# A change to a kernel

A Trainium2 kernel in raw Bass. Each change is traced through the code before it is run; then its result is given, and at the end why.

## The inputs

From the reference program:

~~~python
kernel_name = 'mk_xattn_ffn_d1_seqx_r4_0d4963'
~~~

The reference program's inputs, by name, type and shape:

~~~text
x: float32 [16, 128, 256]
ctx_1024: float32 [16, 128, 256]
L0_xattn_Wq_w: float32 [256, 256]
L0_xattn_Wq_b: float32 [256]
L0_xattn_Wk_w: float32 [256, 256]
L0_xattn_Wk_b: float32 [256]
L0_xattn_Wv_w: float32 [256, 256]
L0_xattn_Wv_b: float32 [256]
L0_xattn_Wo_w: float32 [256, 256]
L0_xattn_Wo_b: float32 [256]
L0_ffn_wqkv: float32 [2, 256, 1536]
L0_ffn_q_scale: float32 [2, 64]
L0_ffn_k_scale: float32 [2, 64]
L0_ffn_wo: float32 [2, 512, 256]
L0_ffn_ln_g: float32 [2, 256]
L0_ffn_ln_b: float32 [2, 256]
L0_ffn_w1: float32 [2, 256, 1364]
L0_ffn_b1: float32 [2, 1364]
L0_ffn_w2: float32 [2, 682, 256]
L0_ffn_b2: float32 [2, 256]
~~~

## The kernel

This version passes the check below. Parts that the changes do not touch are left out, as marked.

~~~python
import concourse.bass as bass
from concourse import mybir
from concourse.alu_op_type import AluOpType as ALU
from contextlib import ExitStack
import numpy as np
B, S, D = 16, 128, 256
P = 128
C2 = D // P
XH, XD = 16, 16
DEPTH, H, HD = 2, 8, 64
INNER = H * HD
C4 = INNER // P
HID = int(D * 4 * 2 / 3)
# ... lines 14 to 16 left out
PAIRS = B // 2
QPB = 4
QPP = 2 * QPB
WQKV = C2 * 3 * INNER
WATT = WQKV + C4 * D
W1N = C2 * NM * P
WFFN = W1N + (MFULL + 1) * D
GT = 4
GROUPS = B // GT
# ... lines 26 to 28 left out
class Step:
# ... lines 30 to 36 left out
    def times(self, k, plus=0):
        return k * self.c + plus if self.j is None else self.j * (2 * k) + (k * self.c + plus)
    def half(self, k, plus=0):
        return k * (self.c // 2) + plus if self.j is None else self.j * k + (k * (self.c // 2) + plus)
    def within(self, lo, hi):
        return self.j is not None or lo <= self.c < hi
class Signals:
    def __init__(self, sem):
# ... lines 45 to 65 left out
        self.ffn_w_made = sem("ffn_w_made")
        self.b1_product = sem("b1_product")
        self.b1_made = sem("b1_made")
# ... lines 69 to 74 stand in the diff
        self.rstd_ready = sem("rstd_ready")
        self.z_ready = sem("z_ready")
        self.zT_ready = sem("zT_ready")
# ... lines 78 to 84 left out
        self.V_ready = sem("V_ready")
# ... lines 86 to 90 left out
        self.QM_ready = sem("QM_ready")
# ... lines 92 to 100 left out
        self.xout_ready = sem("xout_ready")
# ... lines 102 to 119 left out
        self.q_ready = sem("q_ready")
        self.k_ready = sem("k_ready")
        self.v_ready = sem("v_ready")
# ... lines 123 to 126 left out
        self.qk_ab_ready = sem("qk_ab_ready")
# ... lines 128 to 130 left out
        self.v_lo_ready = sem("v_lo_ready")
# ... lines 132 to 141 left out
        self.max_ready = sem("max_ready")
        self.scores_ready = sem("scores_ready")
        self.exp_done = sem("exp_done")
        self.E_ready = sem("E_ready")
        self.p1_ready = sem("p1_ready")
        self.p2_ready = sem("p2_ready")
# ... lines 148 to 164 left out
        self.ffn_out_ready = sem("ffn_out_ready")
        self.y_ffn_ready = sem("y_ffn_ready")
        self.b2_added = sem("b2_added")
def wait(engine, semaphore, value):
    if not (isinstance(value, int) and value <= 0):
        engine.wait_ge(semaphore, value)
# ... lines 171 to 183 left out
def program(nc, x, ctx, wx, bx, bo, watt, scales, rot, wffn, lng, b1, b2, consts, out):
    fp32, f32r, bf16, fp16 = mybir.dt.float32, mybir.dt.float32r, mybir.dt.bfloat16, mybir.dt.float16
# ... lines 186 to 190 left out
    def sem(name):
        return held.enter_context(nc.semaphore(name))
    def f(ap):
        return ap.bitcast(fp32)
# ... lines 195 to 197 left out
    x_all = sb("x_all", [P, B, D])
    y_all = sb("y_all", [P, B, D])
    y_shift = sb("y_shift", [P, B, P])
    att_hi = sb("att_hi", [P, WATT], f32r)
    att_lo = sb("att_lo", [P, WATT], f32r)
# ... lines 203 to 205 left out
    rot_tab = sb("rot_tab", [P, 2, 2, HD])
    rot_scaled = sb("rot_scaled", [P, DEPTH, 2, 2, HD])
    bx_sb = sb("bx_sb", [P, 3, C2])
    bo_sb = sb("bo_sb", [P, D])
    b2_sb = sb("b2_sb", [P, DEPTH, D])
# ... lines 211 to 215 left out
    neg_half = sb("neg_half", [P, H * 2])
# ... lines 217 to 221 left out
    bn2 = sb("bn2", [P, 2, 6])
    mv2 = sb("mv2", [P, 2, 2])
    rstd2 = sb("rstd2", [P, 2])
# ... lines 225 to 236 stand in the diff
    QM_hi = [sx(f"QM_hi{i}", [P, C2, 2, 2, P], f32r) for i in range(2)]
    QM_lo = [sx(f"QM_lo{i}", [P, C2, 2, 2, P], f32r) for i in range(2)]
# ... lines 239 to 279 stand in the diff
        return sb(name, shape, dt, held_f)
    z4 = sf("z4", [P, GT, D])
    zf_hi, zf_lo = (sf(n, [P, C2, GT * P], f32r) for n in ("zf_hi", "zf_lo"))
# ... lines 283 to 286 left out
    bank = [held.enter_context(nc.psum_tensor(f"bank{i}", [P, 512], fp32)) for i in range(8)]
    g = Signals(sem)
    block = held.enter_context(nc.Block())
    def wx_part(t, n, c):
        return t[:, (n * C2 + c) * D:(n * C2 + c + 1) * D]
    def wqkv_part(t, c, n):
        return t[:, c * 3 * INNER + n * INNER:c * 3 * INNER + (n + 1) * INNER]
    def wo_part(t, c):
        return t[:, WQKV + c * D:WQKV + (c + 1) * D]
    def w1_part(t, c, m):
        return t[:, (c * NM + m) * P:(c * NM + m + 1) * P]
    def w2_part(t, m):
        return t[:, W1N + m * D:W1N + (m + 1) * D]
    wx_raw = y_all[:, 8:16, :].rearrange("p b d -> p (b d)")
    def hT(t, c):
        return t[:, c * (P + 1):c * (P + 1) + P]
# ... lines 303 to 308 left out
    FIRST = 1
    TILE0 = [l * B for l in range(DEPTH)]
    GRP0 = [l * GROUPS for l in range(DEPTH)]
    @block.sync
    def _(sp):
# ... lines 314 to 316 left out
        sp.dma_start(ctx_sb[0][:, :, :], ctx_dram[:, 0:2, :]).then_inc(g.ctx0_loaded, 16)
# ... lines 318 to 323 left out
        sp.dma_start(ctx_sb[1][:, :, :], ctx_dram[:, 2:4, :]).then_inc(g.ctx1_loaded, 16)
        sp.dma_start(stage[:, 0:WATT], watt[0]).then_inc(g.watt_loaded, 16)
        with sp.Fori(1, PAIRS // 2) as j:
            for slot in range(2):
                sp.wait_ge(g.cT_ready, j * 2 + (slot - 1))
                sp.dma_start(ctx_sb[slot][:, :, :], ctx_dram[:, bass.ds(j * 4 + 2 * slot, 2), :]
                             ).then_inc((g.ctx0_loaded, g.ctx1_loaded)[slot], 16)
        for l in range(DEPTH):
            sp.wait_ge(g.att_w_made, (l + 1) * PAIRS if l == 0 else PAIRS + GROUPS)
            sp.dma_start(stage[:, 0:WFFN], wffn[l]).then_inc(g.wffn_loaded, 16)
            with sp.Fori(0, B) as t:
                sp.wait_ge(g.y_att_ready, t + (TILE0[l] + 1))
                sp.dma_start(y_shift[1:P, bass.ds(t, 1), :], y_all[0:P - 1, bass.ds(t, 1), P:D]
# ... lines 337 to 341 left out
        with sp.Fori(0, GROUPS) as gr:
            sp.wait_ge(g.y_ffn_ready, gr * 2 + (2 * GRP0[DEPTH - 1] + 2 + FIRST))
# ... lines 344 to 347 left out
    def _(pe):
        def split_product(out_ap, l_hi, l_lo, r_hi, r_lo, first, last):
            nc.tensor.matmul(out_ap, l_hi, r_hi, start=first, stop=False)
            nc.tensor.matmul(out_ap, l_hi, r_lo, start=False, stop=False)
            return nc.tensor.matmul(out_ap, l_lo, r_hi, start=False, stop=last)
# ... lines 353 to 359 left out
        def project_z(h):
            pe.wait_ge(g.z_ready, h.times(1, 1))
            if h.j is None:
# ... lines 363 to 365 left out
            for b in range(2):
                for c in range(C2):
                    last = nc.tensor.transpose(v[:, c, b, :], z_sb[:, b, c * P:(c + 1) * P], ident)
# ... lines 369 to 372 left out
            for b in range(2):
                for c in range(C2):
                    last = nc.tensor.transpose(v[:, c, b, :], ctx_sb[h.slot][:, b, c * P:(c + 1) * P], ident)
            last.then_inc(g.cT_ready, 1)
        def project_qk(h, n, to, t_hi, t_lo):
            v = bank[to][:, :].rearrange("p (o n) -> p o n", o=C2)
            for o in range(C2):
                for c in range(C2):
                    last = split_product(
# ... lines 382 to 384 left out
        def project_q(h):
            if h.j is None and h.c == 0:
                pe.wait_ge(g.wx_lo_made, 4)
            pe.wait_ge(g.zT_lo_ready, h.times(1, 1))
            if h.j is None:
                wait(pe, g.q32_ready, h.c)
            wait(pe, g.xOT_lo_ready, h.times(1, -2))
            project_qk(h, 0, 2, zT_hi, zT_lo).then_inc(g.Q_ready, 1)
        def project_k(h):
            pe.wait_ge(g.cT_lo_ready, h.times(1, 1))
            pe.wait_ge(g.zT_lo_ready, h.times(1, 1))
            project_qk(h, 1, 0, cT_hi, cT_lo).then_inc(g.K_ready, 1)
        def project_v(h):
            pe.wait_ge(g.cT_lo_ready, h.times(1, 1))
            v = bank[1][:, :].rearrange("p (b n) -> p b n", b=2)
            for b in range(2):
                for c in range(C2):
                    last = split_product(v[:, b, :], cT_hi[:, c, b, :], cT_lo[:, c, b, :],
                                         wx_part(ffn_hi, 2, c), wx_part(ffn_lo, 2, c), c == 0, c == C2 - 1)
            last.then_inc(g.V_ready, 1)
# ... lines 405 to 415 left out
        def x_scores(p, q):
            b, r, n = q // QPB, q % QPB, q % 2
            if q == 0:
                pe.wait_ge(g.QM_ready, p.times(1, 1))
                pe.wait_ge(g.K_lo_ready, p.times(1, 1))
            pe.wait_ge(g.xmax_ready, p.times(QPP, q + 1))
            wait(pe, g.xE_ready, p.times(QPP, q - 1))
# ... lines 423 to 429 left out
        def x_weighted(p, q):
            b, r, n = q // QPB, q % QPB, q % 4
            if q == 0:
                pe.wait_ge(g.V_lo_ready, p.times(1, 1))
            if r == 0:
                wait(pe, g.xO_ready, p.times(2, b))
            pe.wait_ge(g.xp2_ready, p.times(QPP, q + 1))
            v = bank[7][:, 0:XH * (XD + 1)].rearrange("p (h n) -> p h n", h=XH)
            for c in range(C2):
                for e in range(2):
                    h, i = c * 8 + 2 * r + e, 2 * c + e
                    nc.tensor.matmul(v[:, h, :], x_p1[n][:, i, :], V_hi[p.slot][:, b, h, :], start=True, stop=False)
                    nc.tensor.matmul(v[:, h, :], x_p1[n][:, i, :], V_lo[p.slot][:, b, h, :], start=False, stop=False)
                    last = nc.tensor.matmul(v[:, h, :], x_p2[n][:, i, :], V_hi[p.slot][:, b, h, :], start=False, stop=True)
            last.then_inc(g.xPV_ready, 1)
        def x_transpose_o(t, h):
            pe.wait_ge(g.xO_ready, t.times(2, 2))
            if h is not None:
# ... lines 448 to 455 left out
        def x_output(t, h):
            pe.wait_ge(g.xOT_lo_ready, t.times(1, 1))
            if h is not None:
# ... lines 459 to 462 left out
            for b in range(2):
                for c in range(C2):
                    last = split_product(v[:, b, :], xOT_hi[:, c, b, :], xOT_lo[:, c, b, :],
                                         wx_part(ffn_hi, 3, c), wx_part(ffn_lo, 3, c), c == 0, c == C2 - 1)
            last.then_inc(g.xout_ready, 1)
# ... lines 468 to 470 left out
        def x_step(p):
            head, tail = p + 1, p + (-1)
            heads, tails = head.within(0, PAIRS), tail.within(0, PAIRS)
# ... lines 474 to 487 stand in the diff
                    if q == 0:
                        project_z(head)
# ... lines 490 to 495 left out
                if tails:
                    if q == 4:
# ... lines 498 to 503 stand in the diff
            if a.within(0, 1) and a.j is None:
                wait(pe, g.y_ffn_ready, t0 // B * 2 * GROUPS + FIRST)
                wait(pe, g.x_ready, PAIRS)
            if a.j is None:
                wait(pe, g.hT_lo_ready, t0 + a.c)
            wait(pe, g.y_att_ready, a.times(1, t0 - SKEW))
# ... lines 510 to 528 stand in the diff
            if h == 1:
                pe.wait_ge(g.qk_lo_ready, t.times(2, 2 * t0 + h))
            v = bank[3][:, :].rearrange("p (n j t) -> p n j t", n=2, j=2)
# ... lines 532 to 543 left out
            last = nc.tensor.matmul(bank[4][:, :], ident_bf[:, :], causal[:, :, :], start=False, stop=True,
                                    skip_group_check=True)
            last.then_inc(g.guess_ready, 1)
# ... lines 547 to 552 stand in the diff
                last = scores_less_max(v[:, j, :, :], kh[:, j, :], kl[:, j, :], qh[:, j, :, :], ql[:, j, :, :],
                                       nm[t.slot][h][:, 2 * j:2 * j + 2])
            last.then_inc(g.scores_ready, 1)
        def att_weighted(t, t0, h):
            if h == 0:
                pe.wait_ge(g.v_lo_ready, t.times(1, t0 + 1))
            pe.wait_ge(g.p2_ready, t.times(2, 2 * t0 + h + 1))
            wait(pe, g.O_ready, t.times(2, 2 * t0 + h))
            v = bank[6][:, 0:4 * (HD + 1)].rearrange("p (h n) -> p h n", h=4)
            for i in range(4):
                vh, vl = v_hi[t.slot][:, 4 * h + i, :], v_lo[t.slot][:, 4 * h + i, :]
                nc.tensor.matmul(v[:, i, :], p1[h][:, i, :], vh, start=True, stop=False)
                nc.tensor.matmul(v[:, i, :], p1[h][:, i, :], vl, start=False, stop=False)
                last = nc.tensor.matmul(v[:, i, :], p2[h][:, i, :], vh, start=False, stop=True)
            last.then_inc(g.PV_ready, 1)
# ... lines 568 to 576 left out
        def att_output(t, t0):
            pe.wait_ge(g.OT_lo_ready, t.times(1, t0 + 1))
            for c in range(C4):
                last = split_product(bank[7][:, 0:D], OT_hi[:, c, :], OT_lo[:, c, :],
                                     wo_part(att_hi, c), wo_part(att_lo, c), c == 0, c == C4 - 1)
            last.then_inc(g.att_out_ready, 1)
        def att_step(t0):
            def body(i):
                a, b, c, d = i + 2, i + 1, i, i + (-1)
# ... lines 586 to 608 stand in the diff
                    att_guess(b, t0, 0)
                    att_transpose_qk(b, t0, 1)
                if on(a + 1):
# ... lines 612 to 630 left out
        def ffn_up(gr, m):
# ... lines 632 to 636 left out
            for k in range(2 if m < MFULL else 1):
                for c in range(C2):
                    w = [w1_part(t, c, 2 * m + k) for t in (ffn_hi, ffn_lo)]
                    last = split_product(bank[a + k][:, :], w[0], w[1], zf_hi[:, c, :], zf_lo[:, c, :], c == 0, c == C2 - 1)
            last.then_inc(g.h_ready, 1)
        def ffn_down(gr):
            wait(pe, g.y_ffn_ready, gr * 2 + FIRST)
            for i in range(2):
                for t in range(2):
                    for m in range(MFULL + 1):
# ... lines 647 to 650 left out
                        last = split_product(bank[6 + i][:, t * D:(t + 1) * D], u_hi[rows, m, cols], u_lo[rows, m, cols],
                                             w2_part(ffn_hi, m)[rows, :], w2_part(ffn_lo, m)[rows, :], m == 0, m == MFULL)
                last.then_inc(g.ffn_out_ready, 1)
        for l in range(DEPTH):
            t0, g0 = TILE0[l], GRP0[l]
# ... lines 656 to 674 left out
    def _(act):
# ... lines 676 to 678 left out
        for n in range(4):
            cols = slice(n * 2 * D, (n + 1) * 2 * D)
            copy(ffn_hi[:, cols], wx_raw[:, cols]).then_inc(g.wx_hi_made, 1)
        act.wait_ge(g.vectors_loaded, 7 * 16)
        def x_exp(p, q):
            n = q % 4
            act.wait_ge(g.xscores_ready, p.times(QPP, q + 1))
            wait(act, g.xp2_ready, p.times(QPP, q - 3))
            nc.scalar.activation(x_E[n].rearrange("p i t -> p (i t)"), bank[5 + q % 2][:, :], ACT.Exp,
                                 scale=float(XD) ** -0.5).then_inc(g.xE_ready, 1)
            act.wait_ge(g.xE_ready, p.times(QPP, q + 1))
            wait(act, g.xPV_ready, p.times(QPP, q - 3))
            copy(x_p1[n][:, :, :], x_E[n]).then_inc(g.xp1_ready, 1)
        def x_step(p):
            head, tail = p + 1, p + (-1)
            heads, tails, here = head.within(0, PAIRS), tail.within(0, PAIRS), p.within(0, PAIRS)
            for q in range(QPP):
                if heads and q == 1:
                    act.wait_ge(g.zT_ready, head.times(1, 1))
                    wait(act, g.Q_ready, head.times(1))
                    copy(zT_hi[:, :, :, :].rearrange("p c b t -> p (c b t)"), bank[0][:, :]).then_inc(g.zT_hi_ready, 1)
                    act.wait_ge(g.cT_ready, head.times(1, 1))
                    wait(act, g.V_ready, head.times(1))
                    copy(cT_hi[:, :, :, :].rearrange("p c b t -> p (c b t)"), bank[1][:, :]).then_inc(g.cT_hi_ready, 1)
                if heads and q in (3, 4):
# ... lines 704 to 709 left out
                    for c in range(C2):
                        last = nc.scalar.activation((q32, k32)[n][:, c, :, :].rearrange("p b t -> p (b t)"),
                                                    bank[(2, 0)[n]][:, c * D:(c + 1) * D], ACT.Identity,
                                                    bias=bx_sb[:, n, c:c + 1])
                    last.then_inc((g.q32_ready, g.k32_ready)[n], 1)
                if tails and q == 5:
                    act.wait_ge(g.xOT_ready, tail.times(1, 1))
                    wait(act, g.xout_ready, tail.times(1))
                    for c in range(C2):
                        last = nc.scalar.activation(xOT_hi[:, c, :, :].rearrange("p b t -> p (b t)"),
                                                    bank[2][:, c * D:(c + 1) * D], ACT.Identity, bias=bx_sb[:, 2, c:c + 1])
                    last.then_inc(g.xOT_hi_ready, 1)
                if heads and q == 6:
                    act.wait_ge(g.V_ready, head.times(1, 1))
                    wait(act, g.xPV_ready, head.times(QPP, -QPP))
                    copy(V_hi[head.slot][:, :, :, 0:XD].rearrange("p b h n -> p (b h) n"),
                         bank[1][:, :].rearrange("p (h n) -> p h n", n=XD)).then_inc(g.V_hi_ready, 1)
                if here:
                    x_exp(p, q)
        run_steps(act, x_step, -1, PAIRS, 2, PAIRS - 3)
# ... lines 730 to 732 left out
        def att_hT(a, t0):
            act.wait_ge(g.yT_ready, a.times(1, t0 + 1))
            wait(act, g.v_ready, a.times(1, t0 - 1))
            copy(hT_out(hT_hi[a.slot]), bank[7][:, 0:D].rearrange("p (c t) -> p c t", c=C2)).then_inc(g.hT_hi_ready, 1)
        def att_squares(a, t0, n):
            act.wait_ge((g.q_ready, g.k_ready)[n], a.times(1, t0 + 1))
            wait(act, g.sums_done, a.times(2, 2 * t0 + n - 1))
            nc.scalar.activation(squares[:, n, :], bank[n][:, :], ACT.Square).then_inc(g.squares_ready, 1)
        def att_v(a, t0):
            act.wait_ge(g.v_ready, a.times(1, t0 + 1))
            wait(act, g.PV_ready, a.times(2, 2 * t0 - 2))
            copy(v_hi[a.slot][:, :, 0:HD], bank[2][:, :].rearrange("p (h n) -> p h n", h=H)).then_inc(g.v_hi_ready, 1)
        def att_qk_hi(t, t0, h):
# ... lines 746 to 748 left out
            for e in range(2):
                rows = slice(64 * e, 64 * e + 64)
                copy(qm_hi[t.slot][h][rows, :, e, :], v[rows, 0, :, :])
            copy(k_hi[t.slot][h][:, :, :], v[:, 1, :, :]).then_inc(g.qk_hi_ready, 1)
        def att_qk_bf(t, t0, h):
            wait(act, g.guess_ready, t.times(2, 2 * t0 + h))
            act.wait_ge(g.qk_hi_ready, t.times(2, 2 * t0 + h + 1))
            copy(qm_bf[:, :, :, :], f(qm_hi[t.slot][h][:, :, :, :]))
            copy(k_bf[:, :, :], f(k_hi[t.slot][h][:, :, :])).then_inc(g.qk_bf_ready, 1)
        def att_exp(t, t0, h):
            act.wait_ge(g.scores_ready, t.times(2, 2 * t0 + h + 1))
            wait(act, g.p2_ready, t.times(2, 2 * t0 + h - 1))
            nc.scalar.activation(E[h][:, :, :].rearrange("p i t -> p (i t)"), bank[5][:, :], ACT.Exp).then_inc(g.exp_done, 1)
# ... lines 762 to 765 left out
        def att_oT(t, t0):
            act.wait_ge(g.OT_ready, t.times(1, t0 + 1))
            wait(act, g.att_out_ready, t.times(1, t0))
            copy(OT_hi[:, :, :].rearrange("p c t -> p (c t)"), bank[7][:, :]).then_inc(g.OT_hi_ready, 1)
        def att_step(t0):
            def body(i):
                a, b, c, d = i + 2, i + 1, i, i + (-1)
                on = lambda t: t.within(0, B)
                if on(c):
# ... lines 775 to 785 stand in the diff
                if on(d):
# ... lines 787 to 798 stand in the diff
                    y_copy(a + 2, t0)
            return body
        def ffn_hT(gr):
# ... lines 802 to 816 left out
        def ffn_u_hi(gr, m):
            act.wait_ge(g.u_ready, gr * (MFULL + 1) + (m + 1))
            if m == 0:
                wait(act, g.ffn_out_ready, gr * 2 + FIRST)
            rows = slice(0, P if m < MFULL else 64)
            copy(u_hi[rows, m, :], u32[m % 2][rows, :]).then_inc(g.u_hi_ready, 1)
        def ffn_group(gr, l):
            for m in range(MFULL + 1):
                ffn_gelu(gr, m, l)
                if m > 0:
                    ffn_u_hi(gr, m - 1)
# ... lines 828 to 834 stand in the diff
            act.wait_ge(g.y_att_ready, t0 + B)
            act.wait_ge(g.b1_made, l + 1)
# ... lines 837 to 842 left out
    def _(dve):
# ... lines 844 to 849 left out
        for i in range(2):
            nc.vector.memset(V_hi[i][:, :, :, XD:XD + 1], 1.0).then_inc((g.y_ffn_ready, g.ffn_out_ready)[i], FIRST)
# ... lines 852 to 855 left out
        def ln_stats(h):
            if h.j is None and h.c < 2:
# ... lines 858 to 866 left out
        def ln_apply(h):
            dve.wait_ge(g.rstd_ready, h.times(1, 1))
            wait(dve, g.zT_ready, h.times(1))
            for b in range(2):
                last = nc.vector.tensor_scalar(z_sb[:, b, :], x_all[:, bass.ds(h.times(2, b), 1), :].squeeze(1),
# ... lines 872 to 879 left out
        def x_max(p, q):
            n = q % 2
            dve.wait_ge(g.xguess_ready, p.times(QPP, q + 1))
            wait(dve, g.xscores_ready, p.times(QPP, q - 1))
            nc.vector.tensor_reduce(x_nm[n][:, :], bank[3 + n][:, :].rearrange("p (i t) -> p i t", i=4), AX.X,
                                    ALU.max, negate=True).then_inc(g.xmax_ready, 1)
        def x_p2_part(p, q):
            n = q % 4
            dve.wait_ge(g.xp1_ready, p.times(QPP, q + 1))
            wait(dve, g.xPV_ready, p.times(QPP, q - 3))
            sub(x_p2[n][:, :, :], x_E[n], x_p1[n][:, :, :]).then_inc(g.xp2_ready, 1)
        def x_normalise(p, b):
            dve.wait_ge(g.xPV_ready, p.times(QPP, QPB * (b + 1)))
            v = bank[7][:, 0:XH * (XD + 1)].rearrange("p (h n) -> p h n", h=XH)
            wait(dve, g.xO_ready, p.times(2, b))
            nc.vector.reciprocal(x_rinv[:, :], v[:, :, XD:XD + 1].squeeze(2)).then_inc(g.xrinv_ready, 1)
            dve.wait_ge(g.xrinv_ready, p.times(2, b + 1))
            wait(dve, g.xOT_ready, p.times(1))
            nc.vector.tensor_tensor(x_O[:, b, :].rearrange("p (h n) -> p h n", h=XH), v[:, :, 0:XD],
                                    broadcast(x_rinv[:, :].unsqueeze(2), [P, XH, XD]), ALU.mult).then_inc(g.xO_ready, 1)
        def x_oT_low(t):
            dve.wait_ge(g.xOT_hi_ready, t.times(1, 1))
            wait(dve, g.xout_ready, t.times(1))
            for c in range(C2):
                last = nc.vector.scalar_tensor_tensor(
                    xOT_lo[:, c, :, :].rearrange("p b t -> p (b t)"), bank[2][:, c * D:(c + 1) * D], bx_sb[:, 2, c:c + 1],
                    f(xOT_hi[:, c, :, :]).rearrange("p b t -> p (b t)"), ALU.add, ALU.subtract)
            last.then_inc(g.xOT_lo_ready, 1)
        def x_residual(t):
            dve.wait_ge(g.xout_ready, t.times(1, 1))
# ... lines 910 to 931 left out
        for n in range(4):
            dve.wait_ge(g.wx_hi_made, n + 1)
            cols = slice(n * 2 * D, (n + 1) * 2 * D)
# ... lines 935 to 939 left out
        def x_step(p):
            head, tail = p + 1, p + (-1)
            heads, tails, here = head.within(0, PAIRS), tail.within(0, PAIRS), p.within(0, PAIRS)
            for q in range(QPP):
                if q < QPP - 1 and here:
                    x_max(p, q + 1)
                if q == QPP - 1 and heads:
                    x_max(head, 0)
                if q == 0 and tails:
                    x_p2_part(tail, QPP - 1)
                if q > 0 and here:
                    x_p2_part(p, q - 1)
# ... lines 952 to 958 stand in the diff
                if heads and q in (3, 4):
                    n = q - 3
                    dve.wait_ge((g.q32_ready, g.k32_ready)[n], head.times(1, 1))
                    wait(dve, g.xscores_ready, head.times(QPP, -QPP))
                    src, dst = (q32, k32)[n], (Q_hi, K_hi)[n][head.slot]
# ... lines 964 to 969 stand in the diff
                    ln_apply(head + 1)
                if heads and q == 6:
                    dve.wait_ge(g.V_hi_ready, head.times(1, 1))
                    wait(dve, g.xPV_ready, head.times(QPP, -QPP))
# ... lines 974 to 981 stand in the diff
        def att_hT(a, t0):
            dve.wait_ge(g.hT_hi_ready, a.times(1, t0 + 1))
            wait(dve, g.v_ready, a.times(1, t0 - 1))
            sub(hT_out(hT_lo[a.slot]), bank[7][:, 0:D].rearrange("p (c t) -> p c t", c=C2),
                f(hT_out(hT_hi[a.slot]))).then_inc(g.hT_lo_ready, 1)
        def att_rotate(a, t0, l, n):
            wait(dve, g.qk_sum, a.times(2, 2 * t0 + n - 1))
            v = bank[n][:, :].rearrange("p (h u d) -> p h u d", h=H, u=2)
            tab = rot_scaled[:, l, n, :, :].rearrange("p f (u d) -> p f u d", u=2)
            nc.vector.tensor_tensor(qk_a[:, n, :].rearrange("p (h d) -> p h d", h=H),
                                    bank[n][:, :].rearrange("p (h d) -> p h d", h=H),
                                    broadcast(rot_scaled[:, l, n, 0, :].unsqueeze(1), [P, H, HD]), ALU.mult)
            last = nc.vector.tensor_tensor(qk_b[:, n, :].rearrange("p (h u d) -> p h u d", h=H, u=2), v[:, :, ::-1, :],
                                           broadcast(tab[:, 1, :, :].unsqueeze(1), [P, H, 2, HD // 2]), ALU.mult)
            last.then_inc(g.qk_ab_ready, 1)
        def att_sums(a, t0, n):
            dve.wait_ge(g.squares_ready, a.times(2, 2 * t0 + n + 1))
            wait(dve, g.rnorm_ready, a.times(2, 2 * t0 + n - 1))
            nc.vector.tensor_reduce(ss[:, n, :], squares[:, n, :].rearrange("p (h d) -> p h d", h=H), AX.X,
                                    ALU.add).then_inc(g.sums_done, 1)
        def att_v(a, t0):
            dve.wait_ge(g.v_hi_ready, a.times(1, t0 + 1))
            sub(v_lo[a.slot][:, :, 0:HD], bank[2][:, :].rearrange("p (h n) -> p h n", h=H),
                v_hi[a.slot][:, :, 0:HD]).then_inc(g.v_lo_ready, 1)
        def att_qk_lo(t, t0, h):
            dve.wait_ge(g.qk_hi_ready, t.times(2, 2 * t0 + h + 1))
            v = bank[3][:, :].rearrange("p (n j t) -> p n j t", n=2, j=2)
            for e in range(2):
                rows = slice(64 * e, 64 * e + 64)
                sub(qm_lo[t.slot][h][rows, :, e, :], v[rows, 0, :, :], f(qm_hi[t.slot][h][rows, :, e, :]))
            sub(k_lo[t.slot][h][:, :, :], v[:, 1, :, :], f(k_hi[t.slot][h][:, :, :])).then_inc(g.qk_lo_ready, 1)
# ... lines 1013 to 1016 left out
        def att_p2(t, t0, h):
            dve.wait_ge(g.p1_ready, t.times(2, 2 * t0 + h + 1))
            sub(p2[h][:, :, :], E[h][:, :, :], p1[h][:, :, :]).then_inc(g.p2_ready, 1)
        def att_normalise(t, t0, h):
            dve.wait_ge(g.PV_ready, t.times(2, 2 * t0 + h + 1))
            v = bank[6][:, 0:4 * (HD + 1)].rearrange("p (h n) -> p h n", h=4)
            nc.vector.reciprocal(rinv[:, h, :], v[:, :, HD:HD + 1].squeeze(2)).then_inc(g.rinv_ready, 1)
            dve.wait_ge(g.rinv_ready, t.times(2, 2 * t0 + h + 1))
            wait(dve, g.OT_ready, t.times(1, t0))
            nc.vector.tensor_tensor(O[:, 4 * h * HD:4 * (h + 1) * HD].rearrange("p (h n) -> p h n", h=4), v[:, :, 0:HD],
                                    broadcast(rinv[:, h, :].unsqueeze(2), [P, 4, HD]), ALU.mult).then_inc(g.O_ready, 1)
        def att_oT(t, t0):
            dve.wait_ge(g.OT_hi_ready, t.times(1, t0 + 1))
            wait(dve, g.att_out_ready, t.times(1, t0))
            sub(OT_lo[:, :, :].rearrange("p c t -> p (c t)"), bank[7][:, :],
                f(OT_hi[:, :, :]).rearrange("p c t -> p (c t)")).then_inc(g.OT_lo_ready, 1)
        def att_residual(t, t0):
            dve.wait_ge(g.att_out_ready, t.times(1, t0 + 1))
            y = y_all[:, bass.ds(t.times(1), 1), :].squeeze(1)
            nc.vector.tensor_tensor(y, bank[7][:, 0:D], y, ALU.add).then_inc(g.y_att_ready, 1)
        def att_step(t0, l):
            def body(i):
                a, b, c, d = i + 2, i + 1, i, i + (-1)
# ... lines 1040 to 1069 stand in the diff
        def ffn_stats(gr, n, l):
            dve.wait_ge(g.y_shifted, gr * (16 * GT) + 16 * GT)
            wait_apart(dve, g.fz_ready, gr, g.wait_carried)
            for t in range(GT):
                nc.vector.bn_stats(bn[:, t, 0, :], y_all[:, bass.ds(n * GT + t, 1), 0:P].squeeze(1))
                last = nc.vector.bn_stats(bn[:, t, 1, :], y_shift[:, bass.ds(n * GT + t, 1), :].squeeze(1))
# ... lines 1076 to 1080 left out
        def ffn_normalise(gr, n):
            dve.wait_ge(g.frstd_ready, gr + 1)
            wait(dve, g.fzT_ready, gr * 2)
            for t in range(GT):
                nc.vector.tensor_scalar(z4[:, t, 0:P], y_all[:, bass.ds(n * GT + t, 1), 0:P].squeeze(1),
                                        mv[:, t, 0:1], rstd[:, t:t + 1], ALU.subtract, ALU.mult)
                last = nc.vector.tensor_scalar(z4[:, t, P:D], y_shift[:, bass.ds(n * GT + t, 1), :].squeeze(1),
# ... lines 1088 to 1102 left out
        def ffn_u_lo(gr, m):
            dve.wait_ge(g.u_hi_ready, gr * (MFULL + 1) + (m + 1))
            if m == 0:
                wait(dve, g.ffn_out_ready, gr * 2 + FIRST)
            rows = slice(0, P if m < MFULL else 64)
            sub(u_lo[rows, m, :], u32[m % 2][rows, :], f(u_hi[rows, m, :])).then_inc(g.u_lo_ready, 1)
        def ffn_residual(gr, n):
            dve.wait_ge(g.b2_added, gr + 1)
            for i in range(2):
                dve.wait_ge(g.ffn_out_ready, gr * 2 + (i + 1 + FIRST))
# ... lines 1113 to 1119 left out
                    ffn_u_lo(gr, m - 1)
            ffn_u_lo(gr, MFULL)
        for l in range(DEPTH):
# ... lines 1123 to 1142 stand in the diff
            step = att_step(t0, l)
            step(Step(-SKEW))
            step(Step(-2))
# ... lines 1146 to 1166 left out
    def _(pool):
# ... lines 1168 to 1189 left out
        def x_step(p):
            head, tail = p + 1, p + (-1)
            heads, tails, here = head.within(0, PAIRS), tail.within(0, PAIRS), p.within(0, PAIRS)
            if (p + (-2)).within(0, PAIRS):
                ln_power(p + (-2), rstd2[:, 0:2], mv2[:, :, 1:2].squeeze(2), g.var2_ready, g.eps2_added, g.rstd2_ready)
            if here:
                pool.wait_ge(g.z_ready, p.times(1, 1))
                pair = tiles_of(x_all, p.times(2), 2)
                nc.gpsimd.tensor_tensor(pair, pair, broadcast(bo_sb[:, :].unsqueeze(1), [P, 2, D]), ALU.add).then_inc(g.bo_added, 1)
            if (head + 1).within(1, PAIRS):
                ln_power(head + 1, rstd[:, 0:2], mv[:, 0:2, 1:2].squeeze(2), g.var_ready, g.eps_added, g.rstd_ready)
            if heads:
                n = head.slot
                pool.wait_ge(g.Q_hi_ready, head.times(1, 1))
                nc.gpsimd.tensor_tensor(q_lo[:, :, :, :], q32[:, :, :, :], f(Q_hi[n][:, :, :, :]), ALU.subtract).then_inc(g.q_lo_ready, 1)
# ... lines 1205 to 1209 left out
                nc.gpsimd.tensor_tensor(K_lo[n][:, :, :, :], k32[:, :, :, :], f(K_hi[n][:, :, :, :]), ALU.subtract).then_inc(g.K_lo_ready, 1)
                wait_apart(pool, g.q_lo_ready, head.times(1, 1), g.wait_carried)
                masked(QM_lo[n], q_lo[:, :, :, :], 0)
# ... lines 1213 to 1218 stand in the diff
        def att_rnorm(a, t0, n):
            wait_apart(pool, g.sums_done, a.times(2, 2 * t0 + n + 1), g.wait_carried)
            nc.gpsimd.tensor_scalar(ss[:, n, :], ss[:, n, :], NORM_FLOOR2, 1.0, ALU.max, ALU.mult).then_inc(g.ss_ready, 1)
            pool.wait_ge(g.ss_ready, a.times(2, 2 * t0 + n + 1))
            wait(pool, g.qk_ready, a.times(2, 2 * t0 + n - 1))
            nc.gpsimd.tensor_tensor(rnorm[:, n, :], ss[:, n, :], neg_half[:, 0:H], ALU.pow).then_inc(g.rnorm_ready, 1)
        def att_qk_sum(a, t0, n):
            pool.wait_ge(g.qk_ab_ready, a.times(2, 2 * t0 + n + 1))
            wait(pool, g.qkT_ready, a.times(2, 2 * t0 - 2))
            nc.gpsimd.tensor_tensor(qk[a.slot][:, n, :], qk_a[:, n, :], qk_b[:, n, :], ALU.add).then_inc(g.qk_sum, 1)
        def att_qk_scale(a, t0, n):
            pool.wait_ge(g.qk_sum, a.times(2, 2 * t0 + n + 1))
            pool.wait_ge(g.rnorm_ready, a.times(2, 2 * t0 + n + 1))
            v = qk[a.slot][:, n, :].rearrange("p (h d) -> p h d", h=H)
            nc.gpsimd.tensor_tensor(v, v, broadcast(rnorm[:, n, :].unsqueeze(2), [P, H, HD]), ALU.mult).then_inc(g.qk_ready, 1)
        def att_mask(t, t0, h):
            wait_apart(pool, g.exp_done, t.times(2, 2 * t0 + h + 1), g.wait_carried)
            nc.gpsimd.affine_select(out=E[h][:, :, :], in_=E[h][:, :, :], compare_op=ALU.is_ge, fill=0.0, base=0,
                                    pattern=[[0, 4], [1, P]], channel_multiplier=-1).then_inc(g.E_ready, 1)
        def att_step(t0):
            def body(i):
                a, c, d = i + 2, i, i + (-1)
# ... lines 1241 to 1259 stand in the diff
            nc.gpsimd.tensor_scalar(rstd[:, :], mv[:, :, 1:2].squeeze(2), LN_EPS, 1.0, ALU.add, ALU.mult).then_inc(g.feps_added, 1)
            pool.wait_ge(g.feps_added, gr + 1)
            nc.gpsimd.tensor_tensor(rstd[:, :], rstd[:, :], neg_half[:, 0:GT], ALU.pow).then_inc(g.frstd_ready, 1)
        def ffn_bias(gr, n, l):
            pool.wait_ge(g.fz_ready, gr + 1)
            y = tiles_of(y_all, n * GT, GT)
            last = nc.gpsimd.tensor_tensor(y, y, broadcast(b2_sb[:, l, :].unsqueeze(1), [P, GT, D]), ALU.add)
# ... lines 1267 to 1271 left out
        for l in range(DEPTH):
            t0, g0 = TILE0[l], GRP0[l]
# ... lines 1274 to 1279 left out
            with pool.Fori(0, GROUPS - 1) as j:
                ffn_power(j + (g0 + 1))
                ffn_bias(j + g0, j, l)
                if l + 1 < DEPTH:
# ... lines 1284 to 1286 left out
                    split_weights(att_hi, att_lo, j * n, n, g.att_w_hi, g.att_w_made, j + (PAIRS + 1))
            ffn_bias(g0 + GROUPS - 1, GROUPS - 1, l)
            if l + 1 < DEPTH:
                split_weights(att_hi, att_lo, (GROUPS - 1) * n, n, g.att_w_hi, g.att_w_made, PAIRS + GROUPS)
    held.close()
def constants():
    half = np.arange(0, HD, 2, dtype=np.float32)
    inv_freq = (1.0 / 10000.0 ** (half / HD)).astype(np.float32)
    t = np.arange(S, dtype=np.float32)
    freqs = np.concatenate([t[:, None] * inv_freq[None, :]] * 2, axis=-1).astype(np.float32)
    base = (half + np.float32(0.4 * HD)) / np.float32(1.4 * HD)
# ... lines 1298 to 1300 left out
    sign = np.concatenate([-np.ones(HD // 2), np.ones(HD // 2)]).astype(np.float32)
# ... lines 1302 to 1309 left out
def kernel(**inputs):
# ... lines 1311 to 1331 left out
    def padded(w):
        out = np.zeros(((MFULL + 1) * P, D), w.dtype)
        out[:HID] = w
        return out
    wffn = np.stack([np.concatenate([rows_to_partitions(chunked(a["L0_ffn_w1"][l]).reshape(D, NM * P)),
# ... lines 1337 to 1339 left out
    scales = np.stack([np.stack([a[n], np.roll(a[n], HD // 2, axis=1)], 1) for n in ("L0_ffn_q_scale", "L0_ffn_k_scale")], 1)
# ... lines 1341 to 1348 left out
    args.append(nc.dram_tensor("out_0", (B, S, D), mybir.dt.float32, kind="ExternalOutput").ap())
# ... lines 1350 to 1352 left out
~~~

## The check

Each version is built for the chip and then run in the instruction-level simulator with its race detector on. The run must end, and the outputs must be finite and agree with the reference within bounds. A version can fail by a data race, a semaphore race, a deadlock, NaN or inf, wrong values, a read of memory that it has not written, or a refusal by the build. The simulator fills memory that was never written with NaN and refuses most reads of bytes that still belong to an earlier tile.

## Change 1, to the kernel above

~~~diff
--- before.py
+++ after.py
@@ -69,6 +69,8 @@
         self.w1_scaled = sem("w1_scaled")
         self.zeros_a = sem("zeros_a")
         self.zeros_made = sem("zeros_made")
+        self.qm_zeros_made = sem("qm_zeros_made")
+        self.shift_zero = sem("shift_zero")
         self.bn_done = sem("bn_done")
         self.var_ready = sem("var_ready")
         self.eps_added = sem("eps_added")
@@ -225,12 +227,6 @@
     held_x = ExitStack()
     def sx(name, shape, dt=fp32):
         return sb(name, shape, dt, held_x)
-    ctx_sb = [sx(f"ctx_sb{i}", [P, 2, D]) for i in range(2)]
-    z_sb = sx("z_sb", [P, 2, D])
-    zT_hi, zT_lo = (sx(n, [P, C2, 2, P], f32r) for n in ("zT_hi", "zT_lo"))
-    cT_hi, cT_lo = (sx(n, [P, C2, 2, P], f32r) for n in ("cT_hi", "cT_lo"))
-    q32, k32 = sx("q32", [P, C2, 2, P]), sx("k32", [P, C2, 2, P])
-    q_lo = sx("q_lo", [P, C2, 2, P])
     Q_hi = [sx(f"Q_hi{i}", [P, C2, 2, P], f32r) for i in range(2)]
     K_hi = [sx(f"K_hi{i}", [P, C2, 2, P], f32r) for i in range(2)]
     K_lo = [sx(f"K_lo{i}", [P, C2, 2, P], f32r) for i in range(2)]
@@ -239,41 +235,47 @@
     KM_hi = [sx(f"KM_hi{i}", [P, C2, 2, 2, P], f32r) for i in range(2)]
     V_hi = [sx(f"V_hi{i}", [P, 2, XH, XD + 1], fp16) for i in range(2)]
     V_lo = [sx(f"V_lo{i}", [P, 2, XH, XD + 1], fp16) for i in range(2)]
+    xOT_hi, xOT_lo = (sx(n, [P, C2, 2, P], f32r) for n in ("xOT_hi", "xOT_lo"))
     x_nm = [sx(f"x_nm{i}", [P, 4], bf16) for i in range(2)]
     x_E = [y_shift[:, 4 * i:4 * i + 4, :] for i in range(4)]
     x_p1 = [sx(f"x_p1{i}", [P, 4, P], fp16) for i in range(4)]
-    x_p2 = [sx(f"x_p2{i}", [P, 4, P], fp16) for i in range(4)]
     x_rinv = sx("x_rinv", [P, XH])
     x_O = sx("x_O", [P, 2, D])
-    xOT_hi, xOT_lo = (sx(n, [P, C2, 2, P], f32r) for n in ("xOT_hi", "xOT_lo"))
+    ctx_sb = [sx(f"ctx_sb{i}", [P, 2, D]) for i in range(2)]
+    z_sb = sx("z_sb", [P, 2, D])
+    zT_hi, zT_lo = (sx(n, [P, C2, 2, P], f32r) for n in ("zT_hi", "zT_lo"))
+    cT_hi, cT_lo = (sx(n, [P, C2, 2, P], f32r) for n in ("cT_hi", "cT_lo"))
+    q32, k32 = sx("q32", [P, C2, 2, P]), sx("k32", [P, C2, 2, P])
+    q_lo = sx("q_lo", [P, C2, 2, P])
+    x_p2 = [sx(f"x_p2{i}", [P, 4, P], fp16) for i in range(4)]
     held_x.close()
     held_a = ExitStack()
     def sa(name, shape, dt=fp32):
         return sb(name, shape, dt, held_a)
     y_tile = [sa(f"y_tile{i}", [P, D]) for i in range(2)]
-    hT_hi = [sa(f"hT_hi{i}", [P, 2 * (P + 2)], f32r) for i in range(2)]
-    hT_lo = [sa(f"hT_lo{i}", [P, 2 * (P + 2)], f32r) for i in range(2)]
     squares = sa("squares", [P, 2, INNER])
     ss = sa("ss", [P, 2, H])
     rnorm = sa("rnorm", [P, 2, H])
     qk_a = sa("qk_a", [P, 2, INNER])
     qk_b = sa("qk_b", [P, 2, INNER])
     qk = [sa(f"qk{i}", [P, 2, INNER]) for i in range(2)]
-    qm_hi = [[sa(f"qm_hi{i}{h}", [P, 2, 2, P], f32r) for h in range(2)] for i in range(2)]
-    qm_lo = [[sa(f"qm_lo{i}{h}", [P, 2, 2, P], f32r) for h in range(2)] for i in range(2)]
     k_hi = [[sa(f"k_hi{i}{h}", [P, 2, P], f32r) for h in range(2)] for i in range(2)]
     k_lo = [[sa(f"k_lo{i}{h}", [P, 2, P], f32r) for h in range(2)] for i in range(2)]
     qm_bf = sa("qm_bf", [P, 2, 2, P], bf16)
     k_bf = sa("k_bf", [P, 2, P], bf16)
     nm = [[sa(f"nm{i}{h}", [P, 4], bf16) for h in range(2)] for i in range(2)]
-    v_hi = [sa(f"v_hi{i}", [P, H, HD + 1], fp16) for i in range(2)]
-    v_lo = [sa(f"v_lo{i}", [P, H, HD + 1], fp16) for i in range(2)]
     E = [sa(f"E{h}", [P, 4, P]) for h in range(2)]
     p1 = [sa(f"p1{h}", [P, 4, P], fp16) for h in range(2)]
     p2 = [sa(f"p2{h}", [P, 4, P], fp16) for h in range(2)]
     rinv = sa("rinv", [P, 2, 4])
     O = sa("O", [P, INNER])
     OT_hi, OT_lo = (sa(n, [P, C4, P], f32r) for n in ("OT_hi", "OT_lo"))
+    v_hi = [sa(f"v_hi{i}", [P, H, HD + 1], fp16) for i in range(2)]
+    v_lo = [sa(f"v_lo{i}", [P, H, HD + 1], fp16) for i in range(2)]
+    hT_hi = [sa(f"hT_hi{i}", [P, 2 * (P + 2)], f32r) for i in range(2)]
+    hT_lo = [sa(f"hT_lo{i}", [P, 2 * (P + 2)], f32r) for i in range(2)]
+    qm_hi = [[sa(f"qm_hi{i}{h}", [P, 2, 2, P], f32r) for h in range(2)] for i in range(2)]
+    qm_lo = [[sa(f"qm_lo{i}{h}", [P, 2, 2, P], f32r) for h in range(2)] for i in range(2)]
     held_a.close()
     held_f = ExitStack()
     def sf(name, shape, dt=fp32):
@@ -474,14 +476,14 @@
             here = p.within(0, PAIRS)
             hh = head if heads else None
             for q in range(QPP):
+                if q < 2 and tails:
+                    x_weighted(tail, QPP - 2 + q)
+                if q in (3, 4, 5, 7) and here:
+                    x_weighted(p, q - 2)
                 if q < QPP - 1 and here:
                     x_guess(p, q + 1)
                 if q == QPP - 1 and heads:
                     x_guess(head, 0)
-                if q < 2 and tails:
-                    x_weighted(tail, QPP - 2 + q)
-                if q >= 2 and here:
-                    x_weighted(p, q - 2)
                 if here:
                     x_scores(p, q)
                 if heads:
@@ -498,6 +500,8 @@
                         x_transpose_o(tail, hh)
                     if q == 6:
                         x_output(tail, hh)
+                if q in (2, 6) and here:
+                    x_weighted(p, q - 2)
         run_steps(pe, x_step, -1, PAIRS, 2, PAIRS - 3)
         def att_transpose_y(a, t0):
             pe.wait_ge(g.y_tile_ready, a.times(1, t0 + 1))
@@ -510,19 +514,21 @@
             for c in range(C2):
                 last = nc.tensor.transpose(bank[7][:, c * P:(c + 1) * P], y_tile[a.slot][:, c * P:(c + 1) * P], ident)
             last.then_inc(g.yT_ready, 1)
-        def att_qkv(a, t0, n):
+        def project(a, n):
+            for c in range(C2):
+                last = split_product(bank[n][:, :], hT(hT_hi[a.slot], c), hT(hT_lo[a.slot], c),
+                                     wqkv_part(att_hi, c, n), wqkv_part(att_lo, c, n), c == 0, c == C2 - 1)
+            return last
+        def att_qk(a, t0, n):
             if n == 0:
                 pe.wait_ge(g.hT_lo_ready, a.times(1, t0 + 1))
                 if a.j is None and a.c == 0:
                     pe.wait_ge(g.att_w_made, PAIRS if t0 == 0 else PAIRS + GROUPS)
-            if n < 2:
-                wait(pe, g.qk_ab_ready, a.times(2, 2 * t0 + n - 1))
-            else:
-                wait(pe, g.v_lo_ready, a.times(1, t0))
-            for c in range(C2):
-                last = split_product(bank[n][:, :], hT(hT_hi[a.slot], c), hT(hT_lo[a.slot], c),
-                                     wqkv_part(att_hi, c, n), wqkv_part(att_lo, c, n), c == 0, c == C2 - 1)
-            last.then_inc((g.q_ready, g.k_ready, g.v_ready)[n], 1)
+            wait(pe, g.qk_ab_ready, a.times(2, 2 * t0 + n - 1))
+            project(a, n).then_inc((g.q_ready, g.k_ready)[n], 1)
+        def att_v(b, t0):
+            wait(pe, g.v_lo_ready, b.times(1, t0))
+            project(b, 2).then_inc(g.v_ready, 1)
         def att_transpose_qk(t, t0, h):
             if h == 0:
                 pe.wait_ge(g.qk_ready, t.times(2, 2 * t0 + 2))
@@ -547,6 +553,7 @@
         def att_scores(t, t0, h):
             pe.wait_ge(g.qk_lo_ready, t.times(2, 2 * t0 + h + 1))
             pe.wait_ge(g.max_ready, t.times(2, 2 * t0 + h + 1))
+            wait(pe, g.exp_done, t.times(2, 2 * t0 + h))
             v = bank[5][:, :].rearrange("p (j e t) -> p j e t", j=2, e=2)
             kh, kl, qh, ql = (x[t.slot][h] for x in (k_hi, k_lo, qm_hi, qm_lo))
             for j in range(2):
@@ -586,23 +593,23 @@
                 on = lambda t: t.within(0, B)
                 if on(c):
                     att_scores(c, t0, 0)
-                if on(a):
-                    att_qkv(a, t0, 0)
+                if on(d):
+                    att_weighted(d, t0, 1)
+                if on(b):
+                    att_v(b, t0)
                 if on(c):
                     att_guess(c, t0, 1)
                 if on(a):
-                    att_qkv(a, t0, 1)
+                    att_qk(a, t0, 0)
+                    att_qk(a, t0, 1)
                 if on(c):
-                    att_weighted(c, t0, 0)
                     att_scores(c, t0, 1)
                 if on(d):
                     att_transpose_o(d, t0)
                 if on(b):
                     att_transpose_qk(b, t0, 0)
-                if on(a):
-                    att_qkv(a, t0, 2)
                 if on(c):
-                    att_weighted(c, t0, 1)
+                    att_weighted(c, t0, 0)
                 if on(d):
                     att_output(d, t0)
                 if on(b):
@@ -775,11 +782,12 @@
                     att_qk_hi(c, t0, 1)
                     att_qk_bf(c, t0, 1)
                     att_exp(c, t0, 0)
-                if on(a):
-                    att_squares(a, t0, 0)
+                if on(b):
+                    att_v(b, t0)
                 if on(c):
                     att_p1(c, t0, 0)
                 if on(a):
+                    att_squares(a, t0, 0)
                     att_squares(a, t0, 1)
                 if on(c):
                     att_exp(c, t0, 1)
@@ -787,12 +795,9 @@
                     att_oT(d, t0)
                 if on(b):
                     att_qk_hi(b, t0, 0)
+                    att_qk_bf(b, t0, 0)
                 if on(c):
                     att_p1(c, t0, 1)
-                if on(b):
-                    att_qk_bf(b, t0, 0)
-                if on(a):
-                    att_v(a, t0)
                 if on(a + 1):
                     att_hT(a + 1, t0)
                 if on(a + 2):
@@ -828,7 +833,9 @@
             ffn_u_hi(gr, MFULL)
         for l in range(DEPTH):
             t0, g0 = TILE0[l], GRP0[l]
-            act.wait_ge(g.zeros_made, l + 1)
+            if l == 0:
+                act.wait_ge(g.zeros_made, 1)
+                act.wait_ge(g.qm_zeros_made, 1)
             act.wait_ge(*((g.y_ready, PAIRS) if l == 0 else (g.y_ffn_ready, 2 * GRP0[l] + FIRST)))
             y_copy(Step(0), t0)
             run_steps(act, att_step(t0), -SKEW, B, 2, B - 5)
@@ -952,7 +959,7 @@
                 if heads and q == 1:
                     x_low(head, zT_lo, zT_hi, bank[0][:, :], g.zT_hi_ready, g.zT_lo_ready, g.Q_ready)
                     x_low(head, cT_lo, cT_hi, bank[1][:, :], g.cT_hi_ready, g.cT_lo_ready, g.V_ready)
-                if tails and q == 2:
+                if tails and q == 1:
                     x_normalise(tail, 1)
                 if (p + (-2)).within(0, PAIRS) and q == 2:
                     y_first(p + (-2))
@@ -964,6 +971,8 @@
                     copy(flat(dst), flat(src)).then_inc((g.Q_hi_ready, g.K_hi_ready)[n], 1)
                 if (head + 1).within(1, PAIRS) and q == 2:
                     ln_stats(head + 1)
+                if here and q == 5:
+                    x_normalise(p, 0)
                 if tails and q == 5:
                     x_oT_low(tail)
                 if (head + 1).within(1, PAIRS) and q == 5:
@@ -974,8 +983,6 @@
                     sub(V_lo[head.slot][:, :, :, 0:XD].rearrange("p b h n -> p (b h) n"),
                         bank[1][:, :].rearrange("p (h n) -> p h n", n=XD),
                         V_hi[head.slot][:, :, :, 0:XD].rearrange("p b h n -> p (b h) n")).then_inc(g.V_lo_ready, 1)
-                if here and q == 6:
-                    x_normalise(p, 0)
                 if tails and q == 7:
                     x_residual(tail)
         run_steps(dve, x_step, -1, PAIRS + 1, 2, PAIRS - 3)
@@ -1040,30 +1047,31 @@
                 on = lambda t: t.within(0, B)
                 if on(c):
                     att_qk_lo(c, t0, 1)
+                if on(d):
+                    att_normalise(d, t0, 1)
+                if on(b):
+                    att_v(b, t0)
+                if on(c):
                     att_max(c, t0, 1)
+                    att_p2(c, t0, 0)
                 if on(a):
                     att_sums(a, t0, 0)
                     att_rotate(a, t0, l, 0)
-                if on(c):
-                    att_p2(c, t0, 0)
+                    att_sums(a, t0, 1)
+                if on(d):
+                    att_oT(d, t0)
+                if on(b):
+                    att_qk_lo(b, t0, 0)
                 if on(a):
-                    att_sums(a, t0, 1)
                     att_rotate(a, t0, l, 1)
                 if on(c):
                     att_normalise(c, t0, 0)
                 if on(d):
-                    att_oT(d, t0)
-                if on(b):
-                    att_qk_lo(b, t0, 0)
-                if on(c):
-                    att_p2(c, t0, 1)
-                    att_normalise(c, t0, 1)
-                if on(a):
-                    att_v(a, t0)
-                if on(d):
                     att_residual(d, t0)
                 if on(b):
                     att_max(b, t0, 0)
+                if on(c):
+                    att_p2(c, t0, 1)
                 if on(a + 1):
                     att_hT(a + 1, t0)
             return body
@@ -1123,20 +1131,16 @@
             t0, g0 = TILE0[l], GRP0[l]
             if l > 0:
                 dve.wait_ge(g.y_ffn_ready, 2 * GRP0[l] + FIRST)
-                dve.wait_ge(g.ffn_out_ready, 2 * GRP0[l] + FIRST)
-            for i in range(2):
-                for t in (hT_hi, hT_lo):
-                    nc.vector.memset(f(t[i][:, P + 1:P + 2]), 0.0)
-                for h in range(2):
-                    for t in (qm_hi, qm_lo):
-                        nc.vector.memset(f(t[i][h][64:P, :, 0, :]), 0.0)
-                        nc.vector.memset(f(t[i][h][0:64, :, 1, :]), 0.0)
-                nc.vector.memset(v_hi[i][:, :, HD:HD + 1], 1.0)
-                last = nc.vector.memset(v_lo[i][:, :, HD:HD + 1], 0.0)
-            if l == 0:
-                last = nc.vector.memset(y_shift[0:1, :, :], 0.0)
-            last.then_inc(g.zeros_made, 1)
-            dve.wait_ge(g.zeros_made, l + 1)
+            else:
+                dve.wait_ge(g.xout_ready, PAIRS)
+                for i in range(2):
+                    for t in (hT_hi, hT_lo):
+                        nc.vector.memset(f(t[i][:, P + 1:P + 2]), 0.0)
+                    nc.vector.memset(v_hi[i][:, :, HD:HD + 1], 1.0)
+                    last = nc.vector.memset(v_lo[i][:, :, HD:HD + 1], 0.0)
+                last.then_inc(g.zeros_made, 1)
+                nc.vector.memset(y_shift[0:1, :, :], 0.0).then_inc(g.shift_zero, 1)
+                dve.wait_ge(g.shift_zero, 1)
             if l == 0:
                 dve.wait_ge(g.y_ready, PAIRS)
                 dve.wait_ge(g.rot_scaled_made, 1)
@@ -1213,6 +1217,14 @@
                 masked(QM_lo[n], q_lo[:, :, :, :], 1).then_inc(g.QM_ready, 1)
             if here:
                 split_weights(att_hi, att_lo, p.times(WATT // PAIRS), WATT // PAIRS, g.att_w_hi, g.att_w_made, p.times(1, 1))
+            if p.j is None and p.c == PAIRS - 1:
+                pool.wait_ge(g.V_ready, PAIRS)
+                pool.wait_ge(g.QM_ready, PAIRS)
+                for t in (qm_hi, qm_lo):
+                    for i in range(2):
+                        for h in range(2):
+                            last = nc.gpsimd.memset(f(t[i][h][:, :, :, :]), 0.0)
+                last.then_inc(g.qm_zeros_made, 1)
         x_step(Step(-1))
         pool.wait_ge(g.watt_loaded, 16)
         run_steps(pool, x_step, 0, PAIRS + 1, 2, PAIRS - 3)
@@ -1241,19 +1253,19 @@
                 on = lambda t: t.within(0, B)
                 if on(c):
                     att_mask(c, t0, 0)
+                if on(a):
+                    att_rnorm(a, t0, 0)
+                    att_qk_sum(a, t0, 0)
+                    att_rnorm(a, t0, 1)
+                    att_qk_scale(a, t0, 0)
+                if on(c):
+                    att_mask(c, t0, 1)
+                if on(a):
+                    att_qk_sum(a, t0, 1)
+                    att_qk_scale(a, t0, 1)
                 if on(d):
                     n = WFFN // B
                     split_weights(ffn_hi, ffn_lo, d.times(n), n, g.ffn_w_hi, g.ffn_w_made, d.times(1, t0 + 1))
-                if on(a):
-                    att_rnorm(a, t0, 0)
-                    att_qk_sum(a, t0, 0)
-                if on(c):
-                    att_mask(c, t0, 1)
-                if on(a):
-                    att_rnorm(a, t0, 1)
-                    att_qk_scale(a, t0, 0)
-                    att_qk_sum(a, t0, 1)
-                    att_qk_scale(a, t0, 1)
             return body
         def ffn_power(gr):
             wait_apart(pool, g.fvar_ready, gr + 1, g.wait_carried)
~~~

### Trace

1. Diff, in order.
- Signals: `qm_zeros_made` and `shift_zero` are added.
- `held_x` is reordered: `ctx_sb`, `z_sb`, `zT`, `cT`, `q32`, `k32`, `q_lo`, `x_p2` go last and `xOT` moves earlier.
- `held_a` is reordered: `v_hi/lo`, `hT_hi/lo`, `qm_hi/lo` go last.
- PE `x_step`: `x_weighted` is moved (bank 7).
- PE attention: `att_qkv` is split into `att_qk` (banks 0, 1) and `att_v(b)` (bank 2). `att_scores` gains an `exp_done` wait (bank 5). `att_weighted(d,1)` moves one trip later (bank 6).
- ACT and DVE `att_step` are reordered to match. `x_normalise` is moved in DVE `x_step`.
- Zeroing: once instead of per layer, with `qm` zeroed by Pool.
- Pool `att_step` is reordered.

2. Layout, bytes per partition.
- x: Q_hi, K_hi, K_lo end at 12288; QM_hi 20480; QM_lo 28672; KM_hi 36864; V_hi 39040; V_lo 41216; xOT 45312; x_nm 45328; x_p1 49424; x_rinv 49488; x_O 51536; ctx_sb 55632; z_sb 57680; zT 61776; cT 65872; q32/k32 69968; q_lo 72016; x_p2 76112.
- a: y_tile 2048; squares 6144; ss/rnorm 6272; qk_a 10368; qk_b 14464; qk 22656; k_hi 26752; k_lo 30848; qm_bf, k_bf, nm 32416; E 36512; p1, p2 40608; rinv 40640; O 42688; OT 46784; v 50944; hT 55104; qm 71488.
- If both phases start at one base, `qm` (55104–71488) lies over the end of ctx_sb[1], z_sb, zT, cT, q32/k32 and most of q_lo. x_p2, still live at that point, starts at 72016. Padding of a few bytes does not change this.

3. Does Pool's memset at `p.c == PAIRS - 1` destroy live data? Head 7 is handled at p=6. `pool.wait_ge(g.V_ready, PAIRS)` follows the last read of cT by `project_v`, and so the ctx transposes. The last `QM_ready` follows the q_lo and k32 subtractions on Pool; those followed Q_hi/K_hi on DVE, q32/k32 on ACT, and `Q_ready`/`K_ready`. So zT, cT, q32, k32 and q_lo have no reader left. Head 8 does not exist, so nothing rewrites them. A printed `p.j is None` is needed at p=7: a looped step must satisfy `head + 1 < PAIRS`, so 7 is outside the loop. Pool memset of SBUF fp32 is legal. Closed by the two waits.

4. Who orders `qm` against its writers? ACT waits `qm_zeros_made` before layer 0, then writes qm_hi. DVE's qm_lo write waits `qk_hi_ready`, which comes after ACT's wait. PE reads after `qk_lo_ready`. The whole tile is zeroed, so both half-blocks are zero.

5. DVE zeroing of v and hT (46784–55104) lies over x_p1, x_rinv, x_O and ctx_sb. `dve.wait_ge(g.xout_ready, PAIRS)` follows every `x_weighted`, `x_transpose_o` and ctx read in PE order. y_shift row 0 aliases x_E, whose last reads fed those same products. ACT waits `zeros_made`, 1; later writers of v_lo and hT_lo are on DVE, after its `shift_zero` wait. The DMA into y_shift starts at partition 1, so row 0 persists.

6. Must the constants survive the FFN, since `l > 0` no longer restores them? z4 plus zf is 12288 bytes. The remaining f declarations (lines 283 to 286) are left out. From use, `u32` is two 2048-byte tiles and u_hi/u_lo are (MFULL+1)·2048 each. HID=682 suggests MFULL=5, giving 12288+4096+24576=40960. Two more 2048-byte tiles would make 45056, below v_hi at 46784. The total cannot be proven, but no printed line reaches 46784. Inside attention, `v_hi[...][:, :, 0:HD]` leaves column HD alone and qm writes touch only their own halves. The hT pad needs `hT_out`, which is left out and unchanged. No fault follows.

7. Does dropping DVE's `ffn_out_ready` wait matter? `y_ffn_ready` ≥ 2·4+1=9 is reached by `ffn_residual`, which already waited for `ffn_out_ready`. ACT waits for the same value before `y_copy`. Closed.

8. x_step, middle p=3. PE q=2 ends with weighted(3,0): it waits xO ≥ 6, given by `x_normalise(tail,1)` at DVE q=1, and xp2 ≥ 25, given at DVE q=1. That normalise needs xPV ≥ 24, from weighted(2,7) at the top of PE q=1, which needs xp2 24 from DVE q=0. At q=5, weighted(3,3) needs xp2 28 (DVE q=4) and precedes `x_guess(3,6)`. DVE q=5 takes that guess, then normalise(3,0) with xPV ≥ 28. `xOT_ready` ≥ 3 came at PE q=4, so x_O is free. PE q=6: x_output needs xOT_lo (DVE q=5, after normalise), then weighted(3,4) needs xO ≥ 7, also DVE q=5. exp(3,4) needs xPV ≥ 25 (PE q=2), and PE needs its result only later. No cycle, and bank 7 stays guarded by `xO_ready`. At p=0, tails are absent and weighted(0,0) needs xO ≥ 0. At p=8, PE does only weighted(7,6) and (7,7), with DVE normalise(7,1) at q=1.

9. hT slot with `att_v` delayed. At trip i, ACT's hT(a+1) writes tile i+3, which shares the slot of b=i+1. Its wait `a.times(1, t0 - 1)` is t0+i+2, met only when V of tile i+1 is done. DVE's hT_lo has the same wait. Closed.

10. v slots. att_v(b) overwrites tile d's v. ACT waits PV ≥ 2·t0+2b−2 = 2(t0+d+1), which is weighted(d,1), issued on PE just before `att_v(b)`. DVE v_lo follows `v_hi_ready`. Bank 2 is reused after `v_lo_ready` of c.

11. Banks and tiles. Bank 5: scores(c,0) waits exp(d,1); scores(c,1) waits exp(c,0). Bank 6: weighted(c,0) waits O ≥ 2c, normalise(d,1). O's first half is rewritten only after `OT_ready` of d. Banks 0 and 1: rotate(n) stays behind sums(n), which waits for ACT's squares(n), so the two engines' reads of one bank are ordered and `qk_ab_ready` covers both. E[h] waits for the previous p2. The hidden p1 wait is not judged.

12. Deadlock in a full trip? PE scores(c,0), weighted(d,1), v(b) need only trip i−1 results. guess(c,1) needs ACT's first work. scores(c,1) needs max(c,1), which sits behind normalise(d,1) and v(b), both already fed. weighted(c,0) needs p2(c,0), hence p1 after exp(c,0), ACT v(b) and mask(c,0). output(d) needs DVE oT(d) behind sums(a,0/1) and rotate(a,0), fed by both q/k products, and ACT oT(d) behind exp(c,1), fed by scores(c,1). guess(b,0) needs qk_bf(b,0), now ahead of p1(c,1). Pool's mask(c,1) waits exp(c,1), and no earlier Pool item needs p1(c,1). At i=16, weighted(15,1), transpose, output and residual drain. Closed.

13. Pool order. rnorm(a,1) waits `qk_ready` ≥ 2a, scale(a−1,1), from the trip before; scale(a,0) makes 2a+1. Counts stay in order. The ffn split at the end delays only `ffn_w_made`.

14. Weighing: no fault found. The riskiest access is Pool's `qm` memset over x buffers, closed by `V_ready` and `QM_ready`. The residual doubt is whether the unseen f tiles stay below 46784. The forecast is a pass.

Verdict before the run: it passes the check (chance of passing: 82 in 100).

### Result

The version passed the check.

## Why change 1 passed

A near version failed with a data race:

~~~text
PsumBankConflict: PSUM bank conflict (core 0): PE WRITE(bank5) and the earlier Activation READ(bank5) both use PSUM bank 5, partitions 0-31, and nothing orders them: the earlier instruction is Activation instruction #519 and engine PE is only synchronized with Activation instructions through #518.
Prior Instruction I-5673 : ACT Activation wait:S[p2_ready]>=29 out=[dt.float32@E0_set:[[512, 128], [1, 512]]] in=[dt.float32@bank5_set:[[512, 128], [1, 512]], 0, 1, 0] func=ActivationFunctionType.Exp  update:S[exp_done]++1
[cut]
~~~

From that version to this one:

~~~diff
--- before.py
+++ after.py
@@ -554,4 +554,5 @@
             pe.wait_ge(g.qk_lo_ready, t.times(2, 2 * t0 + h + 1))
             pe.wait_ge(g.max_ready, t.times(2, 2 * t0 + h + 1))
+            wait(pe, g.exp_done, t.times(2, 2 * t0 + h))
             v = bank[5][:, :].rearrange("p (j e t) -> p j e t", j=2, e=2)
             kh, kl, qh, ql = (x[t.slot][h] for x in (k_hi, k_lo, qm_hi, qm_lo))
~~~

The easiest break is bank 5, which PE writes in `att_scores` and ACT reads in `att_exp`. In the old order PE ran `att_weighted(c, t0, 0)` before `att_scores(c, t0, 1)`. Its `p2_ready` wait implied that exp(c,0) had finished reading. The change moves that call after the scores, so this protection goes.

The new `wait(pe, g.exp_done, t.times(2, 2 * t0 + h))` replaces it: every earlier exp must finish before the bank is overwritten.

The near version differs only by that line. Its message names an exp waiting `S[p2_ready]>=29`. Since `att_exp` waits for 2·t0+2t+h−1, that is layer 0, t=15, h=0. The PE write is likely scores(15,1); the message does not name it.

Only the last tile is exposed in the printed order. For c≤14, DVE's `att_v(b, t0)` precedes `att_max(c, t0, 1)` and waits for ACT's `att_v`, issued after exp(c,0), so `max_ready` carried the order. At c=15, b=16 is off and that link vanishes. For h=0, `qk_lo_ready` follows `att_qk_hi(b, t0, 0)`, issued on ACT after exp(c,1).

The rule, that two engines may not use one PSUM bank unordered, is in the message. The Trainium skill's PSUM page agrees: collisions in one bank and quadrant raise an error and corrupt data.

On a chip. No chip run of this version is shown, and a pass in the simulator leaves that open.

The trace in hindsight. The forecast was right. Step 11 decided it: "scores(c,0) waits exp(d,1); scores(c,1) waits exp(c,0)". It did not notice that exp(15,0) is the one read which no other wait covers.

Step 8 is false in "At p=8, PE does only weighted(7,6) and (7,7)": with `tails` true, PE also runs `x_transpose_o` at q=4 and `x_output` at q=6, as step 5 needs.

Step 3's "a looped step must satisfy" rested on the left-out `run_steps`; step 6's u and f sizes rested on left-out declarations. The pass settles, for the simulator, the doubt that the zeros and ones outlast the FFN and the overlay of `qm` on the x buffers.

To carry over. When a reordering moves a PE call whose wait also kept another engine's PSUM reads ahead of the next write, check the reused bank at the last trip too, where a neighbouring tile's calls drop out and take implied ordering with them.
